# Second attention layer: key placement split between VectorE and ScalarE, projection order and score start rearranged, filler matmuls added after the first layer

A Trainium2 kernel in raw Bass, reviewed for correctness before it was run.

## The reference

~~~python
import numpy as np
import jax
import jax.numpy as jnp
def _softmax(x, axis=-1):
    return jax.nn.softmax(x, axis=axis)
def _gelu(x):
    return jax.nn.gelu(x, approximate=True)
def _silu(x):
    return jax.nn.silu(x)
def _sigmoid(x):
    return jax.nn.sigmoid(x)
def _layernorm(x, axis=-1, eps=1e-05):
    m = jnp.mean(x, axis=axis, keepdims=True)
    v = jnp.var(x, axis=axis, keepdims=True)
    return (x - m) / jnp.sqrt(v + eps)
def _scatter_add(tgt, idx, src, axis=0):
    return tgt.at[idx].add(src)
def _segment_sum(src, seg, n):
    return jax.ops.segment_sum(src, seg, n)
kernel_name = 'mk_vit_tower_postln_d1_tok_img768_r4_7d75a7'
def setup_inputs(seed: int=0):
    np.random.seed(seed)
    _w = jnp.asarray
    def _rec_inputs():
        import jax
        import jax.numpy as jnp
        _rk = jax.random.key(seed)
        x = 7.57192e-06 + 1.00007 * jax.random.normal(jax.random.fold_in(_rk, 1), (64, 3, 224, 224), jnp.float32)
        return x
    x = _rec_inputs()
    def _L0_tok_setup():
        import jax, jax.numpy as jnp
        import numpy as np
        IMAGE_SIZE = 224
        NUM_CHANNELS = 3
        NUM_BINS = 16
        EMBED_DIM = 192
        FILTER_SIZE = 96
        CROP = 2 * FILTER_SIZE
        BIN_SIZE = CROP * CROP // NUM_BINS
        IN_FEATURES = NUM_CHANNELS * BIN_SIZE
        SEQ_LEN = NUM_BINS + 1
        def _sorted_radial_indices(H, W):
            y, x = np.meshgrid(np.arange(H), np.arange(W), indexing='ij')
            d = np.sqrt((x - W / 2.0) ** 2 + (y - H / 2.0) ** 2).reshape(-1)
            return jnp.asarray(np.argsort(d, kind='stable'))
        def _sinusoidal_pe(seq_len, d):
            pos = np.arange(seq_len)[:, None].astype(np.float32)
            div = np.exp(np.arange(0, d, 2).astype(np.float32) * (-np.log(10000.0) / d))
            pe = np.zeros((seq_len, d), dtype=np.float32)
            pe[:, 0::2] = np.sin(pos * div)
            pe[:, 1::2] = np.cos(pos * div)
            return jnp.asarray(pe)
        key = jax.random.key(seed)
        k1, k2, k3 = jax.random.split(key, 3)
        images = jax.random.normal(k1, (64, NUM_CHANNELS, IMAGE_SIZE, IMAGE_SIZE), dtype=jnp.float32)
        cls_token = jax.random.normal(k2, (1, 1, EMBED_DIM), dtype=jnp.float32)
        W = jax.random.normal(k3, (EMBED_DIM, IN_FEATURES), dtype=jnp.float32) * 0.02
        b = jnp.zeros((EMBED_DIM,), dtype=jnp.float32)
        return {'images': images, 'cls_token': cls_token, 'W': W, 'b': b}
    _L0_tok_all = _L0_tok_setup()
    _L0_tok_in = {k: v for k, v in _L0_tok_all.items() if k in ('cls_token', 'W', 'b')}
    del _L0_tok_all
    def _L0_attn_setup():
        import jax, jax.numpy as jnp
        import numpy as np
        B, S, D, H = (8, 256, 192, 12)
        HS = D // H
        key = jax.random.key(seed)
        k1, k2, k3 = jax.random.split(key, 3)
        x = jax.random.normal(k1, (B, S, D), dtype=jnp.float32)
        W_attn = jax.random.normal(k2, (D, 3 * H * HS), dtype=jnp.float32) * 0.02
        b_attn = jnp.zeros((3 * H * HS,), dtype=jnp.float32)
        W_proj = jax.random.normal(k3, (H * HS, D), dtype=jnp.float32) * 0.02
        b_proj = jnp.zeros((D,), dtype=jnp.float32)
        return {'x': x, 'W_attn': W_attn, 'b_attn': b_attn, 'W_proj': W_proj, 'b_proj': b_proj}
    _L0_attn_all = _L0_attn_setup()
    _L0_attn_in = {k: v for k, v in _L0_attn_all.items() if k in ('W_attn', 'b_attn', 'W_proj', 'b_proj')}
    del _L0_attn_all
    def _L0_ffn_setup():
        import jax, jax.numpy as jnp
        import numpy as np
        B, N, DIM, HEADS = (4, 256, 192, 12)
        HIDDEN, E, TOPK = (768, 8, 2)
        EPS = 1e-05
        def _layernorm(x, g, b):
            mu = jnp.mean(x, axis=-1, keepdims=True)
            var = jnp.var(x, axis=-1, keepdims=True)
            return (x - mu) * jax.lax.rsqrt(var + EPS) * g + b
        key = jax.random.key(seed)
        ks = jax.random.split(key, 10)
        s = 0.02
        return {'x': jax.random.normal(ks[0], (B, N, DIM), dtype=jnp.float32), 'ln1_g': jnp.ones((DIM,), jnp.float32), 'ln1_b': jnp.zeros((DIM,), jnp.float32), 'qkv_w': jax.random.normal(ks[1], (3 * DIM, DIM), jnp.float32) * s, 'proj_w': jax.random.normal(ks[2], (DIM, DIM), jnp.float32) * s, 'proj_b': jnp.zeros((DIM,), jnp.float32), 'ln2_g': jnp.ones((DIM,), jnp.float32), 'ln2_b': jnp.zeros((DIM,), jnp.float32), 'gate_w': jax.random.normal(ks[3], (E, DIM), jnp.float32) * s, 'gate_b': jnp.zeros((E,), jnp.float32), 'w1': jax.random.normal(ks[4], (E, HIDDEN, DIM), jnp.float32) * s, 'b1': jnp.zeros((E, HIDDEN), jnp.float32), 'w2': jax.random.normal(ks[5], (E, DIM, HIDDEN), jnp.float32) * s, 'b2': jnp.zeros((E, DIM), jnp.float32)}
    _L0_ffn_all = _L0_ffn_setup()
    _L0_ffn_in = {k: v for k, v in _L0_ffn_all.items() if k in ('ln1_g', 'ln1_b', 'qkv_w', 'proj_w', 'proj_b', 'ln2_g', 'ln2_b', 'gate_w', 'gate_b', 'w1', 'b1', 'w2', 'b2')}
    del _L0_ffn_all
    return {'x': x, 'L0_tok_cls_token': _L0_tok_in['cls_token'], 'L0_tok_W': _L0_tok_in['W'], 'L0_tok_b': _L0_tok_in['b'], 'L0_attn_W_attn': _L0_attn_in['W_attn'], 'L0_attn_b_attn': _L0_attn_in['b_attn'], 'L0_attn_W_proj': _L0_attn_in['W_proj'], 'L0_attn_b_proj': _L0_attn_in['b_proj'], 'L0_ffn_ln1_g': _L0_ffn_in['ln1_g'], 'L0_ffn_ln1_b': _L0_ffn_in['ln1_b'], 'L0_ffn_qkv_w': _L0_ffn_in['qkv_w'], 'L0_ffn_proj_w': _L0_ffn_in['proj_w'], 'L0_ffn_proj_b': _L0_ffn_in['proj_b'], 'L0_ffn_ln2_g': _L0_ffn_in['ln2_g'], 'L0_ffn_ln2_b': _L0_ffn_in['ln2_b'], 'L0_ffn_gate_w': _L0_ffn_in['gate_w'], 'L0_ffn_gate_b': _L0_ffn_in['gate_b'], 'L0_ffn_w1': _L0_ffn_in['w1'], 'L0_ffn_b1': _L0_ffn_in['b1'], 'L0_ffn_w2': _L0_ffn_in['w2'], 'L0_ffn_b2': _L0_ffn_in['b2']}
def reference(x, L0_tok_cls_token, L0_tok_W, L0_tok_b, L0_attn_W_attn, L0_attn_b_attn, L0_attn_W_proj, L0_attn_b_proj, L0_ffn_ln1_g, L0_ffn_ln1_b, L0_ffn_qkv_w, L0_ffn_proj_w, L0_ffn_proj_b, L0_ffn_ln2_g, L0_ffn_ln2_b, L0_ffn_gate_w, L0_ffn_gate_b, L0_ffn_w1, L0_ffn_b1, L0_ffn_w2, L0_ffn_b2):
    import jax
    import jax.numpy as jnp
    def _L0_tok_ref(images, cls_token, W, b):
        import jax, jax.numpy as jnp
        import numpy as np
        IMAGE_SIZE = 224
        NUM_CHANNELS = 3
        NUM_BINS = 16
        EMBED_DIM = 192
        FILTER_SIZE = 96
        CROP = 2 * FILTER_SIZE
        BIN_SIZE = CROP * CROP // NUM_BINS
        IN_FEATURES = NUM_CHANNELS * BIN_SIZE
        SEQ_LEN = NUM_BINS + 1
        def _sorted_radial_indices(H, W):
            y, x = np.meshgrid(np.arange(H), np.arange(W), indexing='ij')
            d = np.sqrt((x - W / 2.0) ** 2 + (y - H / 2.0) ** 2).reshape(-1)
            return jnp.asarray(np.argsort(d, kind='stable'))
        def _sinusoidal_pe(seq_len, d):
            pos = np.arange(seq_len)[:, None].astype(np.float32)
            div = np.exp(np.arange(0, d, 2).astype(np.float32) * (-np.log(10000.0) / d))
            pe = np.zeros((seq_len, d), dtype=np.float32)
            pe[:, 0::2] = np.sin(pos * div)
            pe[:, 1::2] = np.cos(pos * div)
            return jnp.asarray(pe)
        B, C, H, Wd = images.shape
        f = jnp.fft.fftshift(jnp.fft.fft2(images))
        y, x = jnp.meshgrid(jnp.arange(H), jnp.arange(Wd), indexing='ij')
        mask = (jnp.abs(x - Wd // 2) <= FILTER_SIZE) & (jnp.abs(y - H // 2) <= FILTER_SIZE)
        f = f * mask.astype(f.dtype)
        cy, cx = (H // 2, Wd // 2)
        f = f[:, :, cy - FILTER_SIZE:cy + FILTER_SIZE, cx - FILTER_SIZE:cx + FILTER_SIZE]
        power = jnp.abs(f).astype(jnp.float32)
        idx = _sorted_radial_indices(CROP, CROP)
        power_sorted = power.reshape(B, C, CROP * CROP)[:, :, idx]
        ps = power_sorted.reshape(B, C, NUM_BINS, BIN_SIZE)
        tokens = ps.transpose(0, 2, 1, 3).reshape(B, NUM_BINS, C * BIN_SIZE)
        tokens = jnp.einsum('bnf,ef->bne', tokens, W) + b
        cls = jnp.broadcast_to(cls_token, (B, 1, EMBED_DIM))
        tokens = jnp.concatenate([cls, tokens], axis=1)
        tokens = tokens + _sinusoidal_pe(SEQ_LEN, EMBED_DIM)[None]
        return tokens
    def _L0_attn_ref(x, W_attn, b_attn, W_proj, b_proj):
        import jax, jax.numpy as jnp
        import numpy as np
        B, S, D, H = (8, 256, 192, 12)
        HS = D // H
        b, s, d = x.shape
        qkv = (x @ W_attn + b_attn).reshape(b, s, 3, H, HS)
        q, k, v = (qkv[:, :, 0], qkv[:, :, 1], qkv[:, :, 2])
        scale = jnp.sqrt(jnp.asarray(HS, dtype=x.dtype))
        scores = jnp.einsum('bqhd,bkhd->bhqk', q, k) / scale
        causal = jnp.tril(jnp.ones((s, s), dtype=bool))
        scores = jnp.where(causal, scores, -jnp.inf)
        attn = jax.nn.softmax(scores, axis=-1)
        out = jnp.einsum('bhqk,bkhd->bqhd', attn, v).reshape(b, s, H * HS)
        return out @ W_proj + b_proj
    def _L0_ffn_ref(x, ln1_g, ln1_b, qkv_w, proj_w, proj_b, ln2_g, ln2_b, gate_w, gate_b, w1, b1, w2, b2):
        import jax, jax.numpy as jnp
        import numpy as np
        B, N, DIM, HEADS = (4, 256, 192, 12)
        HIDDEN, E, TOPK = (768, 8, 2)
        EPS = 1e-05
        def _layernorm(x, g, b):
            mu = jnp.mean(x, axis=-1, keepdims=True)
            var = jnp.var(x, axis=-1, keepdims=True)
            return (x - mu) * jax.lax.rsqrt(var + EPS) * g + b
        b, n, d = x.shape
        hd = d // HEADS
        scale = hd ** (-0.5)
        h = _layernorm(x, ln1_g, ln1_b)
        qkv = h @ qkv_w.T
        qkv = qkv.reshape(b, n, 3, HEADS, hd).transpose(2, 0, 3, 1, 4)
        q, k, v = (qkv[0], qkv[1], qkv[2])
        attn = jax.nn.softmax(jnp.einsum('bhnd,bhmd->bhnm', q, k) * scale, axis=-1)
        a = jnp.einsum('bhnm,bhmd->bhnd', attn, v)
        a = a.transpose(0, 2, 1, 3).reshape(b, n, d)
        a = a @ proj_w.T + proj_b
        x = x + a
        h2 = _layernorm(x, ln2_g, ln2_b)
        t = h2.reshape(-1, d)
        T = t.shape[0]
        logits = t @ gate_w.T + gate_b
        top_val, top_idx = jax.lax.top_k(logits, TOPK)
        score = jax.nn.softmax(top_val, axis=-1)
        cw = jnp.zeros((T, E), t.dtype).at[jnp.arange(T)[:, None], top_idx].add(score)
        out = jnp.zeros_like(t)
        for e in range(E):
            he = jax.nn.gelu(t @ w1[e].T + b1[e], approximate=False)
            ye = he @ w2[e].T + b2[e]
            out = out + cw[:, e:e + 1] * ye
        return x + out.reshape(b, n, d)
    h = _L0_tok_ref(x, L0_tok_cls_token, L0_tok_W, L0_tok_b)
    h = _layernorm(h + _L0_attn_ref(h, L0_attn_W_attn, L0_attn_b_attn, L0_attn_W_proj, L0_attn_b_proj), axis=-1)
    h = _layernorm(h + _L0_ffn_ref(h, L0_ffn_ln1_g, L0_ffn_ln1_b, L0_ffn_qkv_w, L0_ffn_proj_w, L0_ffn_proj_b, L0_ffn_ln2_g, L0_ffn_ln2_b, L0_ffn_gate_w, L0_ffn_gate_b, L0_ffn_w1, L0_ffn_b1, L0_ffn_w2, L0_ffn_b2), axis=-1)
    return h
_drawn_inputs = setup_inputs
def setup_inputs(seed=0):
    import zlib
    import numpy as np
    out = dict(_drawn_inputs(seed))
    spreads = {'L0_tok_b': (0.0, 0.8),
     'L0_attn_b_attn': (0.0, 0.8),
     'L0_attn_b_proj': (0.0, 0.377),
     'L0_ffn_ln1_g': (1.0, 0.6),
     'L0_ffn_ln1_b': (0.0, 0.8),
     'L0_ffn_proj_b': (0.0, 0.1),
     'L0_ffn_ln2_g': (1.0, 0.6),
     'L0_ffn_ln2_b': (0.0, 0.745),
     'L0_ffn_gate_b': (0.0, 0.341),
     'L0_ffn_b1': (0.0, 0.754),
     'L0_ffn_b2': (0.0, 0.1)}
    factors = {}
    for name, (base, spread) in spreads.items():
        noise = np.random.default_rng([zlib.crc32(name.encode()), seed]).standard_normal(out[name].shape)
        drawn = base * np.exp(spread * noise) if base else spread * noise
        out[name] = jnp.asarray(drawn.astype(out[name].dtype))
    for name, factor in factors.items():
        out[name] = (out[name] * factor).astype(out[name].dtype)
    return out
~~~

## The kernel before

This version passed the check below.

Parts that the change does not touch are left out, as marked.

~~~python
from contextlib import ExitStack
import numpy as np
import concourse.bass as bass
from concourse import mybir
F32 = mybir.dt.float32
I32 = mybir.dt.int32
ALU = mybir.AluOpType
ACT = mybir.ActivationFunctionType
AX_X = mybir.AxisListType.X
P = 128
BATCH, CHANNELS, SIDE = 64, 3, 224
IMGS = BATCH * CHANNELS
HALF = SIDE // 2
CROP = 192
FREQ = CROP // 2 + 1
PAIR = 2 * FREQ
BINS = 16
BIN = CROP * CROP // BINS
CHUNKS = BIN // 2 // P
DIM = 192
SEQ = BINS + 1
RECORDS = FREQ * FREQ
RECORD = CHANNELS * 2 * BATCH
PATCHES = 4
PLAIN = 5
ROWS = RECORDS + PATCHES * P
EPS = 1e-5
TOKENS = BATCH * SEQ
HEADS, HEAD = 12, 16
KH = DIM // 2
HPH = HEADS // 2
UI = 8
UT = UI * SEQ
AUNITS = BATCH // UI
LANES = 4
LANE = P // LANES
HS = HPH * SEQ
SCALE = HEAD ** -0.5
EXPERTS, HIDDEN, TOPK = 8, 768, 2
HT = HIDDEN // P
REST = DIM - P
W1_COLS = HIDDEN + HIDDEN // 2 + HT
TT = -(-TOKENS // P)
TPAD = TT * P
TC = 3 * P
NC = TT // 3
MT = TOKENS * TOPK // P + EXPERTS - 1
SHARE_T = TT - 1
TAIL = TOKENS - SHARE_T * P
def constants():
# ... lines 51 to 83 left out
    return {"dft": dft, "rank_row": np.ascontiguousarray(rank_row), "swaps": swaps, "rank": rank, "causal": causal, "spread": spread, "own_v": own_v, "identity": np.eye(P, dtype=np.float32),
# ... lines 85 to 89 left out
            "iota": np.tile(np.arange(MT, dtype=np.float32), (P, 1)),
            "multiples": np.tile(P * np.arange(TT, dtype=np.float32), (P, 1)),
            "lanes": np.tile(np.arange(P, dtype=np.float32), (P, 1)), "spare_row": (TOKENS + 1.0 + n[:, None]).astype(np.float32),
            "token_no": np.where(n[:, None] + P * np.arange(TT) < TOKENS, n[:, None] + P * np.arange(TT) + 1.0, 0.0).astype(np.float32),
            "not_past": np.tile((e[None, :] <= e[:, None]).astype(np.float32), (P, 1, 1))}
# ... lines 95 to 114 left out
def patch_use():
# ... lines 116 to 120 left out
    return used, [int(rings[:(t + 1) * P].max()) for t in range(PATCHES)]
def at_least(eng, sem, n):
    if not (isinstance(n, int) and n <= 0):
        eng.wait_ge(sem, n)
def pipeline(eng, step, first, loops, end):
    for t in range(first):
        step(t, t)
# ... lines 128 to 134 left out
G_IMGS = 4
GROUPS = IMGS // G_IMGS
UNITS = IMGS // 2
PASSES = 3
PASS_GROUPS = GROUPS // PASSES
PASS_ENDS = [PASS_GROUPS * (p + 1) for p in range(PASSES)]
R_BUFS = 2
R_GROUPS = R_BUFS * PASS_GROUPS
UPG = G_IMGS // 2
PIECES = 8
PIECE = FREQ // PIECES
STORES = 16 * (PIECES + 2)
RINGS_STORED = (((0, 48, 0, 40),),
                ((0, 48, 40, 67), (48, 80, 0, 67)),
                ((0, 80, 67, FREQ), (80, 96, 0, FREQ), (96, FREQ, 0, FREQ - 1), (96, FREQ, FREQ - 1, FREQ)))
Y_RING, FOLD_RING, A_RING, UV_RING, SS_RING = 4, 2, 4, 2, 2
BODY_G = 4
BODY_U = BODY_G * UPG
S2_LAG = 2
SQ_LAG = 1
def spectrum(nc, ctx, sem, xh, table, dft_in, power, w_tok, wt, wt_in, load_constants):
    sb = lambda name, shape, dt=F32: ctx.enter_context(nc.sbuf_tensor(name, shape, dt))
    R = power[0:FREQ].rearrange("p u (k s b) -> p u k s b", s=2, b=BATCH)
# ... lines 158 to 165 left out
    ps1 = ctx.enter_context(nc.psum_tensor("ps1", [P, 2, 2, 512], F32))
    ps2 = ctx.enter_context(nc.psum_tensor("ps2", [P, 2, 2, 512], F32))
# ... lines 168 to 184 left out
    def program_sync(sp):
# ... lines 186 to 198 left out
        AHEAD = 2 * BODY_G
# ... lines 200 to 231 left out
    def program_pool(pool):
# ... lines 233 to 249 left out
        SUM_LAG = 3
# ... lines 251 to 283 left out
    def program_scalar(act):
# ... lines 285 to 304 left out
        ODD = S2_LAG
        SQ = ODD + SQ_LAG
        RT = SQ + 3
# ... lines 308 to 318 left out
    def program_vector(dve):
# ... lines 320 to 340 left out
        ODD = S2_LAG
# ... lines 342 to 351 left out
STORED_OF = [int(ring_of(rank_pairs()[0][2 * q:2 * q + 2]).max()) for q in range(BINS // 2)]
def tokens_of_rings(nc, ctx, sem, rank_row, swaps, index_in, a, table, raw, wt, wt_in, x_all, spare, W, xT, spectrum_done, ring_done, store_ring):
    ps = W["psum"]
    sb = lambda name, shape, dt=F32: ctx.enter_context(nc.sbuf_tensor(name, shape, dt))
    RING, SCALED, SWAPPED = 6, 3, 3
# ... lines 357 to 384 left out
    PAIRS = BINS // 2
    STEPS = PAIRS * CHUNKS
    LAST_PATCH, PATCH_OF = patch_use()
    ENDS_AT = {1: (0,), 5: (1,), CHUNKS: (2,), CHUNKS + 1: (3,)}
    KEEP_AT = {3: (0,), 6: (1,), CHUNKS + 2: (2,), CHUNKS + 3: (3,)}
    ORDER = [(q, chunk) for part in (range(PLAIN), range(PLAIN, CHUNKS)) for q in range(2) for chunk in part]
    LATER = CHUNKS - PLAIN
# ... lines 392 to 399 left out
    def columns_of(n, half):
# ... lines 401 to 403 left out
        return bass.ds(2 * (q * CHUNKS + chunk) + half, 1)
    def by_pairs(eng, step):
        def pair(q, jq):
            for chunk in range(CHUNKS):
                step(q * CHUNKS + chunk, jq * CHUNKS + chunk, q)
        pipeline(eng, pair, 4, [(4, PAIRS, 2)], PAIRS)
    FINISH_AT, TURN_AT, COPY_AT, PROJECT_AT, K_AT, Q_AT, CLS_TURN_AT = 2, 3, 5, 6, 7, 8, 3
    def program_sync(sp):
# ... lines 412 to 415 left out
        ones = a["all_ones"].rearrange("(h p) n -> h (p n)", h=2)[:, 0:xT.shape[2]]
        sp.dma_start(xT[KH:KH + 1], ones[None, :, :]).then_inc(W["pads_set"], 16)
        sp.wait_ge(cls_set, 2)
        sp.dma_start(raw.rearrange("(b s) e -> b s e", s=SEQ)[:, 0, :], cls[:, :]).then_inc(cls_stored, 16)
# ... lines 420 to 508 left out
    def program_scalar(act):
# ... lines 510 to 532 left out
        def scale_ends(t):
            act.wait_ge(ends_in[t], 32)
            at_least(act, patch_done, 2 * (t - 1))
            for e in range(2):
                act.activation(ends_scaled[:, t % 2, e, :].rearrange("p (c b) -> p c b", c=CHANNELS),
                               ends(t)[:, e, :].rearrange("p (c s b) -> p c s b", c=CHANNELS, s=2)[:, :, 1, :],
                               ACT.Identity, scale=swaps[:, 0, 2 * STEPS + 2 * t + e, None]).then_inc(ends_scaled_done, 1)
        def step(n, j, pair):
            for t in KEEP_AT.get(j, ()) if isinstance(n, int) else ():
# ... lines 542 to 544 left out
            for half in range(2):
                last = act.activation(scaled[:, j % SCALED, half, :].rearrange("p (c s b) -> p c s b", c=CHANNELS, s=2),
                                      rows[:, j % RING, half, :].rearrange("p (c s b) -> p c s b", c=CHANNELS, s=2
                                                                           )[:, :, ::-1, :], ACT.Identity,
                                      scale=swaps[:, 0, columns_of(n, half)])
            last.then_inc(scaled_done, 1)
            for t in KEEP_AT.get(j, ()) if isinstance(n, int) else ():
# ... lines 552 to 567 left out
    def program_vector(dve):
# ... lines 569 to 578 left out
        def finish(q, j):
            if isinstance(q, int) and q == 0:
                dve.wait_ge(cls_set, 3)
            dve.wait_ge(points_used, CHUNKS + PLAIN if isinstance(q, int) and q == 0 else (q + 1) * CHUNKS)
            dve.tensor_tensor(tok[:, bass.ds(q, 1), :], ps[:, j % 2, None, 0:DIM], ring_pos[:, bass.ds(q, 1), :], ALU.add
                              ).then_inc(tok_out, 1)
        def batch_k(b, h):
            cls_batch = isinstance(b, int) and b == 0
            first, count = (0, 1) if cls_batch else (2 * b - 1, 2)
            n = count * BATCH
            if cls_batch and h == 0:
                for r in range(len(RINGS_STORED)):
                    ring_done(dve, r)
            dve.wait_ge(batch_mm, b + 1)
            part = ps[0:KH, 4, h * P:h * P + n].rearrange("p (s b) -> p s b", b=BATCH)
            dve.tensor_tensor(by_position(k_own[:, h], first, count),
                              part[:, None, :, :].to_broadcast([KH, HPH, count, BATCH]),
                              W["own"][:, :, None, None].to_broadcast([KH, HPH, count, BATCH]), ALU.mult).then_inc(k_out, 1)
        def join_ends(t):
            at_least(dve, patch_stored[t % 2], t // 2 * 16)
            for e in range(2):
                dve.wait_ge(ends_scaled_done, 2 * t + e + 1)
                dve.scalar_tensor_tensor(
# ... lines 602 to 604 left out
                    in1=ends_scaled[:, t % 2, e, :].rearrange("p (c b) -> p c b", c=CHANNELS),
                    op0=ALU.mult, op1=ALU.add).then_inc(patch_done, 1)
        def step(n, j, pair):
            for t in KEEP_AT.get(j, ()) if isinstance(n, int) else ():
# ... lines 609 to 611 left out
            for half in range(2):
                kept = rows[:, j % RING, half, :].rearrange("p (d b) -> p d b", b=BATCH)
                other = scaled[:, j % SCALED, half, :].rearrange("p (d b) -> p d b", b=BATCH)
                last = dve.scalar_tensor_tensor(out=points[:, j % SWAPPED].rearrange("p c s h b -> p (c s) h b")[:, :, half, :],
                                                in0=kept, scalar=swaps[:, 1, columns_of(n, half)], in1=other,
                                                op0=ALU.mult, op1=ALU.add)
            last.then_inc(points_done, 1)
            if isinstance(n, int) and j == 1:
                add_cls()
            if isinstance(n, int) and j == CHUNKS - 1:
                add_positions()
            b = batch_with(n, j, pair, FINISH_AT)
            if b is not None and not (isinstance(b, int) and b == 0):
                finish(b - 1, b - 1 if isinstance(n, int) else j // CHUNKS - 1)
            for h in range(2):
# ... lines 627 to 631 left out
        for h in range(2):
            batch_k(PAIRS, h)
    def done(eng):
        eng.wait_ge(cls_stored, 16)
        eng.wait_ge(tok_stored, 32)
        eng.wait_ge(turned, PAIRS + 1)
    return program_sync, program_pool, program_tensor, program_scalar, program_vector, done, store_tokens
LOGIT_BANK = (2, 5, 6)
def busy_work(pe, W, bank, count):
    wide = bank.rearrange("p (r n) -> p r n", n=P)
    for _ in range(count):
        pe.matmul(wide, W["identity"], W["all_ones"][:, None, :].to_broadcast([P, 4, P]), start=True, stop=True)
class Chain:
    def __init__(self, eng, sem, per):
        self.eng, self.sem, self.per = eng, sem, per
    def begin(self, item):
        self.base, self.n = item * self.per, 0
# ... lines 649 to 651 left out
    def wait(self):
        self.eng.wait_ge(self.sem, self.base + self.n)
    def end(self):
        assert self.n == self.per, self.n
def attention_buffers(sb, space):
    sizes = [AUNITS // 2 * UI * DIM, 2 * 2 * DIM, 4 * 2 * HEADS * SEQ, 2 * LANES * P, 2 * 2 * DIM]
    at = [sum(sizes[:n]) for n in range(6)]
    v_half = lambda buf: buf.rearrange("p (u r g e) -> p u r g e", u=AUNITS // 2, g=2, r=LANES)
    return {
        "v_own": [v_half(space[0:HS, at[0]:at[1]]), v_half(sb("v_own", [HS, sizes[0]])[:])],
# ... lines 662 to 685 left out
def normalise(dve, c, x, mv, out, powed, sem):
    dve.wait_ge(powed, 2 * (c + 1))
    for t in range(c * 3, c * 3 + 3):
        last = dve.tensor_scalar(out[:, t, :], x[:, t, :], mv[:, t, 0:1], mv[:, t, 1:2], ALU.subtract, ALU.mult)
    last.then_inc(sem, 1)
def attention(sem, name, W, B, layer, raw, x_all, ready):
    S = lambda n: sem(f"{name}_{n}")
    psum = W["psum"]
    xT, q, k_own, v_own, v, s, mx, rs = W["xT"], W["q"], W["k_own"], B["v_own"], B["v"], B["s"], B["mx"], B["rs"]
    pT, o, st, mv = B["pT"], B["o"], B["st"], B["mv"]
    L1 = layer == 1
    xin = W["normed"] if L1 else x_all
    z = W["z"] if L1 else x_all
    G = AUNITS
    SCORE_BANK, TURN_BANK, VALUE_BANK, V_BANK, BACK_BANK, OWN_BANK = 0, 1, 2, 3, 3, 4
    X_BANK, QK_BANK, OUT_BANK = 4, (6, 7, 1, 2), 4
    raw_in = [S(f"raw_in{c}") for c in range(NC)] if not L1 else None
    x_tr, xT_done, qk_mm, q_act, k_dve = [S(n) if L1 else None for n in ("x_tr", "xT", "qk_mm", "q_act", "k_dve")]
    v_mm, v_out, own_mm, v_done = S("v_mm"), S("v_out"), S("own_mm"), S("v_done")
    t_tr, tT_done, twice = [S(n) if L1 else None for n in ("t_tr", "tT", "twice")]
    stat0, pow0 = [S(n) if not L1 else None for n in ("stat0", "pow0")]
    xin_done = W["xin_done"]
    sc_mm, maxed, less, exped, summed = S("sc"), S("maxed"), S("less"), S("exp"), S("sum")
    p_tr, pT_done, av, o_done, o_tr, oT_done = S("p_tr"), S("pT"), S("av"), S("o"), S("o_tr"), S("oT")
    proj, z_done, stat1, pow1, normed = S("proj"), S("z"), S("stat1"), S("pow1"), S("normed")
    lanes = xT[0:KH].rearrange("p h (b s) -> p h b s", s=LANE)
    def images_of(c):
        first, last = [min(BATCH, n * TC // SEQ) for n in (c, c + 1)]
        return first, BATCH if c == NC - 1 else last
    def lane_parts(c):
        at, end = c * TC, min((c + 1) * TC, TOKENS)
        parts = []
        while at < end:
            whole = (end - at) // SEQ if at % SEQ == 0 else 0
            n = whole * SEQ if whole else min(SEQ - at % SEQ, end - at)
            parts.append((at - c * TC, at // SEQ, max(whole, 1), at % SEQ, SEQ if whole else n))
            at += n
        return parts
    def qk_complete(eng):
        if L1:
            eng.wait_ge(q_act, NC * 2)
            eng.wait_ge(k_dve, NC * 2)
        else:
            eng.wait_ge(W["q_out"], BINS // 2 + 1)
            eng.wait_ge(W["k_out"], 2 * (BINS // 2 + 1))
    def by_units(parts, tile_part=None):
        tiles = 0
        for t in range(G + 4):
            for lag, f in parts:
                if lag <= t < G + lag:
                    f(t - lag)
            if tile_part and t >= G + 1:
                while tiles < TT and (t == G + 3 or (output_units(tiles) <= t - 4 and (t > G + 1 or tiles < 4))):
                    tile_part(tiles)
                    tiles += 1
    def output_units(t):
        return min(G, -(-(t + 1) * P // UT))
    def image(u, g, r):
        return (u * 2 + g) * LANES + r
    def program_sync(sp):
        if not L1:
            ready(sp)
            for c in range(NC):
# ... lines 749 to 756 left out
    def program_pool(pool):
        pool.wait_ge(W["in"], W["in_n"])
        pool.wait_ge(W["fills_set"], 2)
        for c in range(NC if L1 else NC + 1):
            if c < NC:
                pool.wait_ge(stat1, 2 * (c + 1))
                inverse_root(pool, W, mv[:, c * 3:c * 3 + 3, 1:2], pow1, 2 * c)
            if not L1 and c >= 1:
                pool.wait_ge(stat0, 2 * c)
                inverse_root(pool, W, B["mv_next"][:, c * 3 - 3:c * 3, 1:2], pow0, 2 * (c - 1))
            if L1:
                pool.wait_ge(z_done, 3 * (c + 1))
                part = slice(c * 3, c * 3 + 3)
                pool.tensor_tensor(x_all[:, part, :], z[:, part, :], x_all[:, part, :], ALU.add).then_inc(twice, 1)
    def program_tensor(pe):
        pe.wait_ge(W["in"], W["in_n"])
        def x_transposes(c):
            pe.wait_ge(xin_done, c + 1)
            for h in range(2):
                at_least(pe, xT_done, 2 * c - 1 + h if c else 0)
                for i in range(3):
                    last = pe.transpose(psum[0:KH, X_BANK + h, i * P:(i + 1) * P], xin[:, c * 3 + i, h * KH:(h + 1) * KH],
                                        W["identity"])
                last.then_inc(x_tr, 1)
        def projections(c):
            pe.wait_ge(xT_done, 2 * (c + 1))
            first, last_img = images_of(c)
            n = (last_img - first) * SEQ
            for t in range(4):
                if c:
                    pe.wait_ge(q_act if t < 2 else k_dve, 2 * c - 1 + t % 2)
                for h in range(2):
                    last = pe.matmul(psum[0:KH, QK_BANK[t], 0:n].rearrange("p (b s) -> p b s", s=SEQ),
                                     W["wqk"][:, h, t * KH:(t + 1) * KH], lanes[:, h, first:last_img, 0:SEQ],
                                     start=(h == 0), stop=(h == 1))
                last.then_inc(qk_mm, 1)
        def project_v(u):
            if L1:
                pe.wait_ge(xT_done, 2 * min(NC, -(-(u + 1) * UT // TC)))
            at_least(pe, v_out, u)
            at_least(pe, oT_done, u - 4)
            for g in range(2):
                for h in range(2):
                    rows = KH if L1 else KH + h
                    first = image(u, g, 0) * LANE
                    last = pe.matmul(psum[:, V_BANK, g * DIM:(g + 1) * DIM], xT[0:rows, h, first:first + P],
                                     W["wv"][0:rows, h, :], start=(h == 0), stop=(h == 1))
            last.then_inc(v_mm, 1)
        def own_values(u):
            pe.wait_ge(v_out, u + 1)
            at_least(pe, v_done, u)
            for r in range(LANES):
                lane = slice(r * LANE, r * LANE + SEQ)
                last = pe.matmul(psum[0:HS, OWN_BANK + r, 0:2 * DIM], W["spread"][lane, :], v[lane, u % 2, :],
                                 start=True, stop=True)
            last.then_inc(own_mm, 1)
        def scores(u):
            if u == 0:
                qk_complete(pe)
            at_least(pe, less, u)
            for g in range(2):
                for h in range(2):
                    for r in range(LANES):
                        first = image(u, g, r) * SEQ
                        last = pe.matmul(psum[r * LANE:(r + 1) * LANE, SCORE_BANK, (g * 2 + h) * HS:(g * 2 + h + 1) * HS],
                                         q[:, h, first:first + LANE], k_own[:, h, :, first:first + SEQ],
                                         start=True, stop=True)
            last.then_inc(sc_mm, 1)
        def p_transposes(u):
            pe.wait_ge(exped, u + 1)
            at_least(pe, pT_done, u)
            for n in range(LANES):
                last = pe.transpose(psum[0:HS, TURN_BANK, n * P:(n + 1) * P],
                                    s[:, u % 4, n * HPH:(n + 1) * HPH, :].rearrange("p h t -> p (h t)"), W["identity"])
            last.then_inc(p_tr, 1)
        def values(u):
# ... lines 833 to 835 left out
            for g in range(2):
                for h in range(2):
                    for r in range(LANES):
                        at = (g * 2 + h) * P + r * LANE
                        last = pe.matmul(psum[r * LANE:(r + 1) * LANE, VALUE_BANK, (g * 2 + h) * KH:(g * 2 + h + 1) * KH],
                                         pT[:, u % 2, at:at + LANE],
                                         v_own[u // (G // 2)][:, u % (G // 2), r, g, h * KH:(h + 1) * KH], start=True, stop=True)
            last.then_inc(av, 1)
        def o_transposes(u):
            pe.wait_ge(o_done, u + 1)
            pe.wait_ge(v_out, min(G, u + 5))
            at_least(pe, oT_done, u)
            for n in range(LANES):
                last = pe.transpose(psum[0:KH, BACK_BANK, n * P:(n + 1) * P],
                                    o[:, u % 2, n * HPH:(n + 1) * HPH, :].rearrange("p h d -> p (h d)"), W["identity"])
            last.then_inc(o_tr, 1)
        def out_projection(t):
# ... lines 853 to 857 left out
            for h in range(2):
                last = pe.matmul(psum[:, OUT_BANK + t % 4, 0:DIM], xT[0:KH + h, h, t * P:(t + 1) * P],
                                 W["wp"][0:KH + h, h, :], start=(h == 0), stop=(h == 1))
            last.then_inc(proj, 1)
# ... lines 862 to 869 left out
        def router_logits(c):
# ... lines 871 to 875 left out
            last.then_inc(W["logits_mm"], 1)
        if L1:
            x_transposes(0)
            x_transposes(1)
# ... lines 880 to 883 left out
        else:
            pe.wait_ge(W["pads_set"], 17)
            qk_complete(pe)
        by_units([(1, scores), (0, project_v), (1, own_values), (2, p_transposes), (3, values), (4, o_transposes)],
                 out_projection)
        if L1:
            pe.wait_ge(less, G)
            pe.wait_ge(o_done, G)
            pe.wait_ge(pT_done, G)
            for c in range(NC + 1):
                if c < NC:
                    busy_work(pe, W, psum[:, VALUE_BANK + 1, :], (1, 2, 0)[c])
                    t_transposes(c)
                if c >= 1:
                    router_logits(c - 1)
    def program_scalar(act):
        act.wait_ge(W["in"], W["in_n"])
        def copy_xT(c):
            for h in range(2):
                act.wait_ge(x_tr, 2 * c + h + 1)
                for at, img, count, pos, n in lane_parts(c):
                    last = act.activation(lanes[:, h, img:img + count, pos:pos + n],
                                          psum[0:KH, X_BANK + h, at:at + count * n].rearrange("p (b s) -> p b s", s=n),
                                          ACT.Identity, scale=W["g1"][:, h:h + 1], bias=W["b1"][:, h:h + 1])
                last.then_inc(xT_done, 1)
        def copy_q(c):
            first, last_img = images_of(c)
            for t in range(2):
                act.wait_ge(qk_mm, c * 4 + t + 1)
                act.activation(q[:, t, first * SEQ:last_img * SEQ], psum[0:KH, QK_BANK[t], 0:(last_img - first) * SEQ], ACT.Copy
                               ).then_inc(q_act, 1)
        def copy_v(u):
            act.wait_ge(v_mm, u + 1)
            at_least(act, own_mm, u - 1)
            act.activation(v[:, u % 2, :], psum[:, V_BANK, 0:2 * DIM], ACT.Copy).then_inc(v_out, 1)
        def exponent(u):
            act.wait_ge(less, u + 1)
            act.activation(s[:, u % 4], s[:, u % 4], ACT.Exp, scale=SCALE).then_inc(exped, 1)
        def copy_pT(u):
            act.wait_ge(p_tr, u + 1)
            at_least(act, av, u - 1)
            act.activation(pT[:, u % 2, :], psum[0:HS, TURN_BANK, 0:LANES * P], ACT.Copy).then_inc(pT_done, 1)
        def copy_oT(u):
            act.wait_ge(o_tr, u + 1)
            turned = psum[0:KH, BACK_BANK, 0:LANES * P].rearrange("p (g h r t) -> p h g r t", g=2, h=2, r=LANES)
            for h in range(2):
                last = act.activation(
                    xT[0:KH, h, u * UT:(u + 1) * UT].rearrange("p (g r t) -> p g r t", g=2, r=LANES),
                    turned[:, h, :, :, 0:SEQ], ACT.Copy)
            last.then_inc(oT_done, 1)
        if L1:
            copy_xT(0)
            copy_xT(1)
            copy_q(0)
            copy_xT(2)
            copy_q(1)
            copy_q(2)
        by_units([(0, copy_v), (1, exponent), (2, copy_pT), (4, copy_oT)])
        if L1:
            for c in range(NC):
                act.wait_ge(t_tr, c + 1)
                for h in range(2):
                    act.activation(W["tT"][:, h, c * TC:(c + 1) * TC], psum[0:KH, h, 0:TC], ACT.Identity,
                                   scale=W["g2"][:, h:h + 1], bias=W["b2"][:, h:h + 1]).then_inc(tT_done, 1)
                store_rows(act, c)
    def store_rows(act, c):
        act.wait_ge(normed, c + 1)
        full = min((c + 1) * 3, SHARE_T)
        for to, cols in ((slice(0, DIM), slice(0, DIM)), (slice(DIM, 2 * P), slice(P, DIM))):
            act.dma_start(W["rows_n"][c * TC:full * P, to].rearrange("(t p) e -> p t e", p=P),
                          W["normed"][:, c * 3:full, cols]).then_inc(W["rows_stored"], 16)
            if c == NC - 1:
                act.dma_start(W["rows_n"][SHARE_T * P:TOKENS, to], W["normed"][0:TAIL, SHARE_T, cols]
                              ).then_inc(W["rows_stored"], 16)
    def program_vector(dve):
        dve.wait_ge(W["in"], W["in_n"])
        def place_k(c):
            first, last_img = images_of(c)
            n = (last_img - first) * SEQ
            for h in range(2):
                dve.wait_ge(qk_mm, c * 4 + 3 + h)
                dve.tensor_tensor(k_own[:, h, :, first * SEQ:last_img * SEQ],
                                  psum[0:KH, QK_BANK[2 + h], None, 0:n].to_broadcast([KH, HPH, n]),
                                  W["own"][:, :, None].to_broadcast([KH, HPH, n]), ALU.mult).then_inc(k_dve, 1)
        if L1:
            for c in range(NC):
                place_k(c)
        marks = 1 if L1 else 2
        def mask_and_max(u):
            dve.wait_ge(sc_mm, u + 1)
            at_least(dve, p_tr, u - 3)
            scores = psum[:, SCORE_BANK, 0:2 * HEADS * SEQ].rearrange("p (h t) -> p h t", t=SEQ)
            if not L1:
                dve.tensor_tensor(s[:, u % 4], scores, W["causal"][:, None, :].to_broadcast([P, 2 * HEADS, SEQ]), ALU.add
                                  ).then_inc(maxed, 1)
                dve.wait_ge(maxed, marks * u + 1)
                scores = s[:, u % 4]
            dve.tensor_reduce(mx[:, u, :], scores, AX_X, ALU.max).then_inc(maxed, 1)
            dve.wait_ge(maxed, marks * (u + 1))
            dve.tensor_tensor(s[:, u % 4], scores, mx[:, u, :, None].to_broadcast([P, 2 * HEADS, SEQ]), ALU.subtract
                              ).then_inc(less, 1)
        def sums(u):
            dve.wait_ge(exped, u + 1)
# ... lines 987 to 989 left out
        def share_out(u):
# ... lines 991 to 993 left out
            dve.tensor_tensor(o[:, u % 2], psum[:, VALUE_BANK, 0:2 * DIM].rearrange("p (h d) -> p h d", d=HEAD),
                              rs[:, u, :, None].to_broadcast([P, 2 * HEADS, HEAD]), ALU.mult).then_inc(o_done, 1)
        def place_v(u):
            dve.wait_ge(own_mm, u + 1)
            for r in range(0, LANES, 2):
                last = dve.tensor_tensor(v_own[u // (G // 2)][:, u % (G // 2), r:r + 2],
                                         psum[0:HS, OWN_BANK + r:OWN_BANK + r + 2, 0:2 * DIM].rearrange(
                                             "p r (g e) -> p r g e", g=2),
                                         W["own_v"][:, None, None, :].to_broadcast([HS, 2, 2, DIM]), ALU.mult)
            last.then_inc(v_done, 1)
        by_units([(1, mask_and_max), (2, sums), (1, place_v), (3, share_out)])
        for c in range(NC + 1 if L1 else NC + 2):
            if c < NC:
                if not L1:
                    dve.wait_ge(raw_in[c], 32 if c == NC - 1 else 16)
                for t in range(c * 3, c * 3 + 3):
# ... lines 1010 to 1014 left out
            if 1 <= c <= NC:
                normalise(dve, c - 1, z, mv, W["normed"] if L1 else x_all, pow1, normed)
                if not L1:
                    dve.wait_ge(normed, c)
                    statistics(dve, c - 1, x_all, B["st_next"], B["mv_next"], stat0)
            if not L1 and c >= 2:
                normalise(dve, c - 2, x_all, B["mv_next"], W["normed"], pow0, xin_done)
        dve.wait_ge(normed, NC)
    def done(eng):
        eng.wait_ge(normed, NC)
        if L1:
            eng.wait_ge(tT_done, 2 * NC)
            eng.wait_ge(twice, NC)
    return program_sync, program_pool, program_tensor, program_scalar, program_vector, done
def experts(nc, ctx, sem, W, x_all, rows_n, acc, out, attention_done):
    sb = lambda n, shape, dt=F32: ctx.enter_context(nc.sbuf_tensor(f"moe_{n}", shape, dt))
    S = lambda n: sem(f"moe_{n}")
# ... lines 1032 to 1076 left out
    w2_in, route_mm, route, e_done, counted, slot_done = (
        S("w2_in"), S("route_mm"), S("route"), S("e_done"), S("counted"), S("slot"))
    row_in, x_tr, rowT_done, w1_set, h_mm, g_done, y_mm, y_done = (
        [S(f"row_in{i}") for i in range(4)], S("x_tr"), S("rowT"), S("w1_set"), S("h_mm"), S("g_done"),
        S("y_mm"), S("y"))
    marked, found, rows_known, base_stored, added = S("marked"), S("found"), S("rows_known"), S("base_stored"), S("added")
# ... lines 1083 to 1085 left out
    STORED = 16 * (2 * NC + 2)
    AHEAD = 5
    BIAS_BANK = (6, 7, 0, 5, 4)
    U = 4
    ROUTE_MARKS = 12
    LEVELS = 4
    def by_tiles(eng, parts):
        lags = max(lag for lag, _ in parts)
        def step(n, j):
# ... lines 1095 to 1097 left out
        first = 2 * U
        pipeline(eng, step, first, [(first, MT, U)], MT + lags)
    def expert_of(i, engine):
        return nc.values_load(tile_expert[0:1, bass.ds(i, 1)], engines=[engine], min_val=0, max_val=EXPERTS - 1,
# ... lines 1102 to 1130 left out
    def program_pool(pool):
        pool.wait_ge(W["rows_stored"], STORED)
        pool.wait_ge(rows_known, 1)
        def fetch(i):
            at_least(pool, x_tr, i - 3)
            pool.indirect_dma_start(out=rowin[:, i % 4, :], out_offset=None, in_=rows_n,
                                    in_offset=bass.IndirectOffsetOnAxis(ap=source[:, i, None], axis=0)
# ... lines 1138 to 1155 left out
    def program_tensor(pe):
# ... lines 1157 to 1183 left out
        def row_transposes(i, j):
# ... lines 1185 to 1187 left out
            last = pe.transpose(psum[:, 0, P:2 * P], rowin[:, j, P:2 * P], W["identity"])
            last.then_inc(x_tr, 1)
        def hidden(i, j):
            pe.wait_ge(rowT_done, 2 * (i + 1))
# ... lines 1192 to 1213 left out
    def program_scalar(act):
# ... lines 1215 to 1221 left out
        def copy_rowT(i, j):
            act.wait_ge(x_tr, i + 1)
            at_least(act, h_mm, 2 * (i - 1))
            for k in range(2):
                act.activation(rowT[:, j % 2, k, :], psum[:, 0, k * P:(k + 1) * P], ACT.Identity,
                               scale=W["g2_rows"][:, k:k + 1], bias=W["be2_rows"][:, k:k + 1]).then_inc(rowT_done, 1)
        def gelu(i, j):
            at_least(act, y_mm, i - 1)
# ... lines 1230 to 1237 left out
    def program_vector(dve):
# ... lines 1239 to 1289 left out
        for k in range(TOPK):
            dve.tensor_tensor(shared[:, k], pick[:, k], share[:, :, k, None].to_broadcast([P, TT, EXPERTS]),
                              ALU.mult).then_inc(share_set, 1)
        dve.wait_ge(share_set, 1 + TOPK)
        dve.tensor_tensor(cw[:, :, :], shared[:, 0], shared[:, 1], ALU.add).then_inc(cw_set, 1)
# ... lines 1295 to 1312 left out
        dve.scalar_tensor_tensor(out=place[:, :, :], in0=start[:, None, :].to_broadcast([P, TT, EXPERTS]),
                                 scalar=float(P), in1=psum[:, 1, 0:TT * EXPERTS].rearrange("p (t e) -> p t e", t=TT),
                                 op0=ALU.mult, op1=ALU.add).then_inc(sh, 1)
        dve.wait_ge(sh, 4)
        dve.tensor_scalar(tile_f[:, :], tile_f[:, :], float(EXPERTS - 1), None, ALU.min).then_inc(sh, 1)
        for k in range(TOPK):
            dve.tensor_tensor(picked[:, k], pick[:, k], place[:, :, :], ALU.mult).then_inc(sh, 1)
        dve.wait_ge(sh, 5 + TOPK)
        dve.tensor_reduce(slot_f[:, :, :], picked[:, :, :, :], AX_X, ALU.add).then_inc(sh, 1)
# ... lines 1322 to 1331 left out
        N = TOPK * TT
# ... lines 1333 to 1355 left out
        dve.tensor_scalar(source[:, :], psum[:, 2, 0:MT], -1.0, 0.0, ALU.add, ALU.max).then_inc(rows_known, 1)
        dve.tensor_scalar(unused[:, :], psum[:, 2, 0:MT], 0.0, W["spare_row"], ALU.is_equal, ALU.mult).then_inc(ah, 1)
        dve.tensor_copy(slot_share[:, :], psum[:, 2, MT:2 * MT]).then_inc(ah, 1)
        dve.wait_ge(ah, 6)
# ... lines 1360 to 1381 left out
INPUTS = ["dft", "rank_row", "swaps", "ring_pos", "cls_pos", "causal", "spread", "own_v", "identity", "own", "before", "all_ones", "iota",
# ... lines 1383 to 1385 left out
def build(nc, a, out):
    dram = lambda name, rows, cols: nc.dram_tensor(name, (rows, cols), F32, kind="Internal").ap()
# ... lines 1388 to 1391 left out
    with ExitStack() as ctx:
        sem = lambda name: ctx.enter_context(nc.semaphore(name))
        rank_row = ctx.enter_context(nc.sbuf_tensor("rank_row", list(a["rank_row"].shape), I32))
        swaps = ctx.enter_context(nc.sbuf_tensor("swaps", list(a["swaps"].shape), F32))
        index_in, wt_in = sem("index_in"), sem("wt_in")
        power = ctx.enter_context(nc.sbuf_tensor("power", [P, R_BUFS, FREQ * 2 * BATCH], F32))
        again = power[:].rearrange("p u n -> p (u n)")
        K_SIZE = HEADS * TOKENS
        W1_SIZE, W2_SIZE = EXPERTS * W1_COLS, EXPERTS * HT * DIM
        WT_SIZE = CHANNELS * 2 * CHUNKS * DIM
        WT_AT = R_BUFS * FREQ * 2 * BATCH - WT_SIZE
# ... lines 1403 to 1406 left out
        sb = lambda n, shape, dt=F32: ctx.enter_context(nc.sbuf_tensor(n, shape, dt))
# ... lines 1408 to 1438 left out
        with ExitStack() as first:
            *spec, stored, root_done, ring_stored, store_ring = spectrum(nc, first, sem, a["x"], table, a["dft"], power, a["w_tok"], wt, wt_in,
                                                load_constants)
        def spectrum_done(eng):
            eng.wait_ge(root_done, GROUPS)
            for s in stored:
                eng.wait_ge(s, STORES)
        def ring_done(eng, r):
            eng.wait_ge(ring_stored[r], 16 * len(RINGS_STORED[r]))
        psum = ctx.enter_context(nc.psum_tensor("psum", [P, 8, 512], F32))
        minus_half = sb("minus_half", [P, 1])
# ... lines 1450 to 1465 left out
        with ExitStack() as third:
            bufs = attention_buffers(lambda n, shape: third.enter_context(nc.sbuf_tensor(n, shape, F32)),
# ... lines 1468 to 1522 left out
def kernel(**inputs):
# ... lines 1524 to 1550 left out
    for n in INPUTS:
        v = np.ascontiguousarray(arrays[n])
        feed[f"in_{n}"] = v
        aps[n] = nc.dram_tensor(f"in_{n}", v.shape, mybir.dt.from_np(v.dtype), kind="ExternalInput").ap()
    out = nc.dram_tensor("out_0", (BATCH, SEQ, DIM), F32, kind="ExternalOutput").ap()
# ... lines 1556 to 1558 left out
~~~

## The change

The change shortens the start of the second attention layer. Key projections now run before query projections. VectorE expands the first six heads of the keys into `k_own` while ScalarE expands the last six with a per-partition `own` scale, so the two halves proceed in parallel. The first unit's scores start once the chunk they read is placed, and the full completion wait moves to `own_values`. Seven filler matmuls at the end of layer 0 keep TensorE busy across the normalisation gap.

~~~diff
--- before.py
+++ after.py
@@ -699,9 +699,10 @@
     G = AUNITS
     SCORE_BANK, TURN_BANK, VALUE_BANK, V_BANK, BACK_BANK, OWN_BANK = 0, 1, 2, 3, 3, 4
     X_BANK, QK_BANK, OUT_BANK = 4, (6, 7, 1, 2), 4
     raw_in = [S(f"raw_in{c}") for c in range(NC)] if not L1 else None
-    x_tr, xT_done, qk_mm, q_act, k_dve = [S(n) if L1 else None for n in ("x_tr", "xT", "qk_mm", "q_act", "k_dve")]
+    x_tr, xT_done, qk_mm, q_act, k_dve, k_act = [S(n) if L1 else None for n in (
+        "x_tr", "xT", "qk_mm", "q_act", "k_dve", "k_act")]
     v_mm, v_out, own_mm, v_done = S("v_mm"), S("v_out"), S("own_mm"), S("v_done")
     t_tr, tT_done, twice = [S(n) if L1 else None for n in ("t_tr", "tT", "twice")]
     stat0, pow0 = [S(n) if not L1 else None for n in ("stat0", "pow0")]
     xin_done = W["xin_done"]
@@ -723,9 +724,10 @@
         return parts
     def qk_complete(eng):
         if L1:
             eng.wait_ge(q_act, NC * 2)
-            eng.wait_ge(k_dve, NC * 2)
+            eng.wait_ge(k_dve, NC)
+            eng.wait_ge(k_act, NC)
         else:
             eng.wait_ge(W["q_out"], BINS // 2 + 1)
             eng.wait_ge(W["k_out"], 2 * (BINS // 2 + 1))
     def by_units(parts, tile_part=None):
@@ -781,11 +783,13 @@
         def projections(c):
             pe.wait_ge(xT_done, 2 * (c + 1))
             first, last_img = images_of(c)
             n = (last_img - first) * SEQ
-            for t in range(4):
-                if c:
-                    pe.wait_ge(q_act if t < 2 else k_dve, 2 * c - 1 + t % 2)
+            for t in (2, 3, 0, 1):
+                if c and t < 2:
+                    pe.wait_ge(q_act, 2 * c - 1 + t)
+                elif c:
+                    pe.wait_ge(k_dve if t == 2 else k_act, c)
                 for h in range(2):
                     last = pe.matmul(psum[0:KH, QK_BANK[t], 0:n].rearrange("p (b s) -> p b s", s=SEQ),
                                      W["wqk"][:, h, t * KH:(t + 1) * KH], lanes[:, h, first:last_img, 0:SEQ],
                                      start=(h == 0), stop=(h == 1))
@@ -802,18 +806,24 @@
                     last = pe.matmul(psum[:, V_BANK, g * DIM:(g + 1) * DIM], xT[0:rows, h, first:first + P],
                                      W["wv"][0:rows, h, :], start=(h == 0), stop=(h == 1))
             last.then_inc(v_mm, 1)
         def own_values(u):
+            if L1 and u == 0:
+                qk_complete(pe)
             pe.wait_ge(v_out, u + 1)
             at_least(pe, v_done, u)
             for r in range(LANES):
                 lane = slice(r * LANE, r * LANE + SEQ)
                 last = pe.matmul(psum[0:HS, OWN_BANK + r, 0:2 * DIM], W["spread"][lane, :], v[lane, u % 2, :],
                                  start=True, stop=True)
             last.then_inc(own_mm, 1)
         def scores(u):
-            if u == 0:
-                qk_complete(pe)
+            if L1 and u == 0:
+                reach = image(u, 1, LANES - 1) * SEQ + LANE
+                c = next(c for c in range(NC) if images_of(c)[1] * SEQ >= reach)
+                pe.wait_ge(q_act, 2 * (c + 1))
+                pe.wait_ge(k_dve, c + 1)
+                pe.wait_ge(k_act, c + 1)
             at_least(pe, less, u)
             for g in range(2):
                 for h in range(2):
                     for r in range(LANES):
@@ -895,8 +905,11 @@
                     busy_work(pe, W, psum[:, VALUE_BANK + 1, :], (1, 2, 0)[c])
                     t_transposes(c)
                 if c >= 1:
                     router_logits(c - 1)
+        else:
+            pe.wait_ge(less, G)
+            busy_work(pe, W, psum[:, SCORE_BANK, :], 7)
     def program_scalar(act):
         act.wait_ge(W["in"], W["in_n"])
         def copy_xT(c):
             for h in range(2):
@@ -908,11 +921,19 @@
                 last.then_inc(xT_done, 1)
         def copy_q(c):
             first, last_img = images_of(c)
             for t in range(2):
-                act.wait_ge(qk_mm, c * 4 + t + 1)
+                act.wait_ge(qk_mm, c * 4 + t + 3)
                 act.activation(q[:, t, first * SEQ:last_img * SEQ], psum[0:KH, QK_BANK[t], 0:(last_img - first) * SEQ], ACT.Copy
                                ).then_inc(q_act, 1)
+        def place_last_heads(c):
+            first, last_img = images_of(c)
+            act.wait_ge(qk_mm, c * 4 + 2)
+            for i in range(HPH):
+                last = act.activation(k_own[:, 1, i, first * SEQ:last_img * SEQ],
+                                      psum[0:KH, QK_BANK[3], 0:(last_img - first) * SEQ], ACT.Identity,
+                                      scale=W["own"][:, i:i + 1])
+            last.then_inc(k_act, 1)
         def copy_v(u):
             act.wait_ge(v_mm, u + 1)
             at_least(act, own_mm, u - 1)
             act.activation(v[:, u % 2, :], psum[:, V_BANK, 0:2 * DIM], ACT.Copy).then_inc(v_out, 1)
@@ -933,11 +954,14 @@
             last.then_inc(oT_done, 1)
         if L1:
             copy_xT(0)
             copy_xT(1)
+            place_last_heads(0)
             copy_q(0)
             copy_xT(2)
+            place_last_heads(1)
             copy_q(1)
+            place_last_heads(2)
             copy_q(2)
         by_units([(0, copy_v), (1, exponent), (2, copy_pT), (4, copy_oT)])
         if L1:
             for c in range(NC):
@@ -959,13 +983,12 @@
         dve.wait_ge(W["in"], W["in_n"])
         def place_k(c):
             first, last_img = images_of(c)
             n = (last_img - first) * SEQ
-            for h in range(2):
-                dve.wait_ge(qk_mm, c * 4 + 3 + h)
-                dve.tensor_tensor(k_own[:, h, :, first * SEQ:last_img * SEQ],
-                                  psum[0:KH, QK_BANK[2 + h], None, 0:n].to_broadcast([KH, HPH, n]),
-                                  W["own"][:, :, None].to_broadcast([KH, HPH, n]), ALU.mult).then_inc(k_dve, 1)
+            dve.wait_ge(qk_mm, c * 4 + 1)
+            dve.tensor_tensor(k_own[:, 0, :, first * SEQ:last_img * SEQ],
+                              psum[0:KH, QK_BANK[2], None, 0:n].to_broadcast([KH, HPH, n]),
+                              W["own"][:, :, None].to_broadcast([KH, HPH, n]), ALU.mult).then_inc(k_dve, 1)
         if L1:
             for c in range(NC):
                 place_k(c)
         marks = 1 if L1 else 2
~~~

## The check

The check is the build for the chip, then a run in the instruction-level simulator with its race detector on. The run must end, and the outputs must be finite and agree with the reference within bounds. The ways it can end:

A. it passes
B. a data race: two accesses to the same memory (SBUF, PSUM or DRAM) that nothing orders, a PSUM bank conflict among them
C. a semaphore race: a wait that different increments can meet, or an increment or clear that is not ordered with a wait and can change what the wait sees
D. deadlock or hang: instructions wait on each other for ever, whether the build finds the cycle, the simulator stops, or the run times out
E. NaN or inf turns up in an output or on the way
F. wrong values: finite, but they differ from the reference by more than the check allows
G. a read of memory that was never written or still holds another tile's data, or an access out of bounds
H. the build refuses the kernel: no space, an operand or instruction that the hardware rules do not allow, or a check of the builder such as low-precision accumulation
I. the chip stops the program with an error

## The review, before the run

The constants are TOKENS 1088, TC 384, NC 3 and G 8. `images_of` gives images 0–22, 22–45 and 45–64, so the chunks are 374, 391 and 323 columns wide. Each fits one PSUM bank.

**`qk_mm` renumbering.** PE now issues t = 2, 3, 0, 1, so chunk c reaches 4c+1 (k0), 4c+2 (k1), 4c+3 (q0) and 4c+4 (q1). `place_k` waits for `c * 4 + 1`, `place_last_heads` for `c * 4 + 2`, and `copy_q` for `c * 4 + t + 3`. All match.

**Reuse of banks 6, 7, 1, 2 between chunks.** For q, PE waits for `2 * c - 1 + t`, which is the count after `copy_q(c-1)` read that bank. For k, `k_dve` and `k_act` each rise by one per chunk, and PE waits for `c`. Totals are `q_act` 6, `k_dve` 3 and `k_act` 3, which `qk_complete` asks for. Each semaphore has one incrementing engine.

**Deadlock.** ScalarE runs copy_xT(0), copy_xT(1), place(0), copy_q(0), copy_xT(2), place(1), copy_q(1), place(2), copy_q(2). PE's chunk 1 needs `k_act` 1, `q_act` 1 and 2, and `xT_done` 4. All come from ScalarE work that needs only chunk 0 and earlier transposes. Chunk 2 is the same one step later. `x_transposes(2)` needs `xT_done` 3 and 4, from `copy_xT(1)`. VectorE's `place_k` is gated only by `qk_mm`. There is no cycle on either side of the elided call order.

**Early `scores(0)`.** Its last image is 7, so `reach` is 7·17+32 = 151, at most 374, and chunk 0 suffices. The waits are `q_act` 2, `k_dve` 1 and `k_act` 1. It writes bank 0, which no projection or x transpose uses. `scores(1)` follows `own_values(0)` in PE order and so stands behind `qk_complete`.

**Banks the old wait protected.** `own_values(0)` writes banks 4–7, and its first statement is now `qk_complete(pe)`. Banks 4 and 5 are also covered by `xT_done` 6 in `projections(2)`. `p_transposes(0)` on bank 1 and `values(0)` on bank 2 come later on PE. `project_v(1)` touches only bank 3 and waits for `v_out`.

**`k_own` across layers.** ScalarE now writes `k_own[:, 1]`, which layer-0 scores read. It first waits on `qk_mm`, which PE raises after those reads. The earlier VectorE writes are ordered through `k_out`. ScalarE and VectorE write disjoint h halves.

**Least trusted place.** `scores(0)` reads `k_own[:, h, :, 0:136]` while chunk 2 of `k_own`, columns 765–1088 of every head, may still be in flight. `projections(2)` has only waited for chunks 0 and 1. The elements are disjoint, but the strided ranges interleave across six heads. A detector using bounding ranges would complain. `store_rows` already issues two DMAs with interleaved columns of `rows_n` and nothing between them, so exact overlap is the likelier test.

**Filler matmuls in layer 0.** `pe.wait_ge(less, G)` proves that VectorE has finished with bank 0: the PSUM read feeds `maxed`, which precedes `less`. Nothing else in shown layer-0 code uses bank 0 afterwards. The next writer is PE itself, with `start=True`. The Trainium skill's "PSUM — Partial Sum Buffer" page says matmuls complete in program order, and `busy_work` already rewrites one bank repeatedly in layer 1. `identity` and `all_ones` stand behind the same `W["in"]` wait as in layer 1, though the load itself is not shown.

**Shapes and numerics.** The output slice is [96, n], the PSUM input is [96, n], and the scale `W["own"][:, i:i+1]` is [96, 1]. Identity with a pointer scale and no bias already appears in `scale_ends`. Assuming `own` is the 0/1 head mask its use suggests, multiplying by it gives the same keys as the old VectorE product. `last.then_inc(k_act, 1)` after six in-order activations follows the `copy_xT` pattern.

**Layer 0 path.** `qk_complete(pe)` still runs before `by_units` in the `else` branch, so dropping it from `scores` loses nothing. One new semaphore is unlikely to exhaust the kernel's semaphores.

Chances: A 87, B 6, C 1, D 2, E 0.5, F 1.5, G 1, H 1, I 0.

Forecast: A

## The result

The version passed the check. It also gave the right result on a Trainium2 chip.

## Which parts matter

Each of these was run through the same check:

- the change without its part at lines 814 to 899 (from `if u == 0:`) of the kernel before: passed the check
- the change without its part at lines 937 to 967 (from `copy_q(0)`) of the kernel before: deadlocked ("DeadlockException: Deadlock detected! / simulate(): machine quiescent with 57 timeline(s) still parked — deadlock: /   core 0 I-1234: parked on SemWait { wait: SyncWait { sync_type: semaphore, id: 210, ant_name: Some("a1_stat1"), wait_mode: sem_ge_imm, wait_value: Some(2), wait_reg: None }, receive_overhead_ns: 35 }")

## Why

**Projection order and `qk_mm`.** PE now issues `for t in (2, 3, 0, 1):`, so chunk c raises `qk_mm` to 4c+1 for the first key half, 4c+2 for the second, then 4c+3 and 4c+4 for the queries. The readers moved with it: `place_k` waits for `c * 4 + 1`, `place_last_heads` for `c * 4 + 2`, and `copy_q` for `c * 4 + t + 3`. Had `copy_q` kept `c * 4 + t + 1`, its first pass could have read bank 6 when only the key matmuls in banks 1 and 2 were finished, since `place_last_heads(0)` before it on ScalarE waits for 2. That slip was not run.

**Reuse of the four projection banks.** Bank 1 is read by VectorE, bank 2 by ScalarE, and banks 6 and 7 by ScalarE. Before chunk c overwrites them, PE waits with `pe.wait_ge(k_dve if t == 2 else k_act, c)` and `pe.wait_ge(q_act, 2 * c - 1 + t)`. `k_dve` and `k_act` each rise once per chunk, so c is the count after chunk c−1 was read. `q_act` rises twice per chunk, ending at 6.

**Producers and waits are one unit.** The run without lines 937 to 967 shows this. That version keeps the definition of `place_last_heads` but removes its three calls, and restores the two-half `place_k`. PE passes chunk 0 without these waits. In chunk 1, t = 2 finds `k_dve` at 1 or more. At t = 3 PE waits for `k_act` 1, and nothing left in the program raises it.

`qk_mm` then stops at 5. In their own code order, `place_k(1)` waits for 7 on VectorE and `copy_q(1)` waits for 7 on ScalarE. VectorE never reaches its layer-1 statistics. The printed wait on `a1_stat1` for 2 fits Pool's first wait on `stat1` in that layer, so it is a late consequence. The message names only one of 57 parked timelines; the step from `k_act` to it is read from the code.

**Early scores.** `scores(0)` reads columns up to 150 of `q` and 135 of `k_own`, and chunk 0 covers 374 columns. It waits for `q_act` 2, `k_dve` 1 and `k_act` 1. Chunk 2 writes columns 765 to 1087 of each head, so the elements are disjoint even if its placement is still running.

**Later units.** `by_units` puts `own_values(0)` after `scores(0)` and before `scores(1)`, `p_transposes(0)` and `values(0)`. Its new `qk_complete(pe)` waits for `q_act` 6, `k_dve` 3 and `k_act` 3. That covers banks 6 and 7 for `own_values`, bank 1 for the transposes, bank 2 for the values, and all of `q` and `k_own` for the other scores.

**Filler matmuls.** `pe.wait_ge(less, G)` means VectorE has already taken every layer-0 score out of bank 0, because the masking add that reads the bank precedes `less`. In the code shown, the next writer is PE's own layer-1 `scores(0)` with `start=True`, and nothing reads the filler result.

The run without lines 814 to 899 restores the old full wait in `scores` and drops the filler, while keeping `qk_complete` in `own_values`. It passed. Neither the early start nor the filler is needed for correctness.

**Not settled.** The PE calls that order the projections are left out. No run shows whether `scores(0)` really overlapped chunk 2's placement. No run removed `qk_complete` from `own_values`; part of its effect may also follow from `v_out` and `less`. No timing is shown.

## On a chip

The Trainium skill's "PSUM — Partial Sum Buffer" page says the hardware does not arbitrate when two engines meet in one bank and quadrant, so a missing wait could show under real timing. The reported right result on a Trainium2 chip agrees with the bank waits in the code, for the run that was made.

## The review in hindsight

The forecast was right. The deciding step was recounting `qk_mm` under the new order and matching every wait to it, together with the totals "`q_act` 6, `k_dve` 3 and `k_act` 3, which `qk_complete` asks for". The run that lost the `place_last_heads` calls and got the two-half `place_k` back deadlocked, which shows that the waits and their producers bind each other.

The place given least trust, `scores(0)` beside chunk 2's placement, was closed on element ranges, and the pass agrees. The remaining doubt about the detector was argued by analogy with `store_rows`. The filler was closed by the right line, `pe.wait_ge(less, G)`. No real flaw.

## What to carry to other kernels

When work moves from one engine to two, recount every semaphore the old engine raised: the increments per trip, the reuse waits and the final totals must agree with one another. Here the new waits without the new producer calls deadlocked. When an issue order is permuted, renumber each reader's wait from the new order. When a full completion wait is moved later, list the banks and buffers it covered and check that each next writer or reader still stands behind it, or behind a wait for the part it touches.
